# A change to a kernel

A Trainium2 kernel in Tile for eight cores. Each change is traced through the code before it is run; then its result is given, and at the end why.

## The inputs

From the reference program:

~~~python
kernel_name = 'mk_conv_seq_d2_conv_nchw256_492b0d'
~~~

The reference program's inputs, by name, type and shape, before any split over the cores:

~~~text
x: bfloat16 [16, 256, 32, 32]
L0_conv_w_qkv: bfloat16 [768, 256]
L0_conv_w_proj: bfloat16 [256, 256]
L0_conv_b_proj: bfloat16 [256]
L0_conv_g1: bfloat16 [256]
L0_conv_beta1: bfloat16 [256]
L0_conv_g2: bfloat16 [256]
L0_conv_beta2: bfloat16 [256]
L0_conv_w1: bfloat16 [1024, 256]
L0_conv_b1: bfloat16 [1024]
L0_conv_w2: bfloat16 [256, 1024]
L0_conv_b2: bfloat16 [256]
L1_conv_wf: bfloat16 [32, 256]
L1_conv_bf: bfloat16 [32]
L1_conv_wg: bfloat16 [32, 256]
L1_conv_bg: bfloat16 [32]
L1_conv_wh: bfloat16 [32, 256]
L1_conv_bh: bfloat16 [32]
L1_conv_wv: bfloat16 [256, 32]
L1_conv_bv: bfloat16 [256]
L1_conv_gamma: bfloat16 [1]
~~~

## The kernel

This version passes the check below. Lines that stand in the diff are not repeated here, as marked.

~~~python
from concourse import mybir
from concourse.masks import make_identity
from concourse.kernels.custom_comms.mesh import tile_mesh_allgather_device
F32 = mybir.dt.float32
F32R = mybir.dt.float32r
F16 = mybir.dt.float16
BF16 = mybir.dt.bfloat16
AF = mybir.ActivationFunctionType
OP = mybir.AluOpType
AX = mybir.AxisListType
SHIFT = 32.0
SCALE = 32.0 ** -0.5
def input_shard_spec():
    return {"x": (("core_a", "core_b", "hbm"), None, None, None)}
def kernel(tc, ins, outs):
    nc = tc.nc
    nc.scalar.preload_act_table_set("natural_log_exp_and_others")
    with (
        tc.sbuf_pool(name="const", bufs=1) as cp,
        tc.sbuf_pool(name="end", bufs=1) as ep,
        tc.psum_pool(name="ps", bufs=1) as pp,
    ):
# ... lines 23 to 29 stand in the diff
    for _ in g:
        pass
class Feed:
    def __init__(self, *gens):
        self.gens = list(gens)
    def step(self, n=1):
        for _ in range(n):
            while self.gens:
                try:
                    next(self.gens[0])
                    break
                except StopIteration:
                    self.gens.pop(0)
    def drain(self):
        while self.gens:
            self.step()
class Kernel:
    def __init__(self, tc, nc, ins, outs, cp, wp, pp):
        self.tc, self.nc, self.ins, self.out = tc, nc, ins, outs[0]
# ... lines 49 to 55 stand in the diff
        return self.wp.tile(shape, dt, name=tag, tag=tag, bufs=bufs)
    def ps_s(self):
# ... lines 58 to 67 stand in the diff
        drain(self.stats(0))
        self.wqkv([0, 2])
        drain(self.qk(0, 0))
# ... lines 71 to 85 stand in the diff
        self.wqkv([1, 3])
        yield
        yield from self.qk(0, 1)
    def rest1(self):
        self.vscale(1)
        for pr in range(3):
            yield from self.vproj(1, pr)
    def load(self):
        nc, ins, ct, wt = self.nc, self.ins, self.ct, self.wt
        na = wt("y", [128, 2048], BF16, 2)
        nc_ = wt("y", [128, 2048], BF16, 2)
        nb = wt("hr", [128, 4096], BF16, 1)
        def part(t, a, b, c):
            return t[:, a : a + b * c].rearrange("p (b c) -> p b c", b=b)
        self.wq_n = part(na, 0, 6, 256)
        self.wp_n = part(na, 1536, 2, 256)
        gb = part(nc_, 0, 4, 256)
        self.w1_n = part(nb, 0, 8, 256)
        self.w2_n = part(nb, 2048, 2, 1024)
        self.g1b, self.be1b, self.g2b, self.be2b = (gb[:, j, :] for j in range(4))
        self.x = [ct("x%d" % i, [128, 2, 1024], BF16) for i in range(2)]
        for k in range(2):
            nc.sync.dma_start(
                self.x[0][:, k, :], ins["x"][0, 128 * k : 128 * k + 128, :, :].rearrange("p a b -> p (a b)")
            )
        nc.scalar.dma_start(self.g1b, ins["L0_conv_g1"][:].partition_broadcast(128))
        for j in (0, 2, 4):
            nc.scalar.dma_start(
                self.wq_n[:, j : j + 2, :],
                ins["L0_conv_w_qkv"][128 * j : 128 * j + 256, :].rearrange("(j p) c -> p j c", p=128),
            )
        for t, n in ((self.be1b, "beta1"), (self.g2b, "g2"), (self.be2b, "beta2")):
            nc.sync.dma_start(t, ins["L0_conv_" + n][:].partition_broadcast(128))
        for k in range(2):
            nc.sync.dma_start(
                self.x[1][:, k, :], ins["x"][1, 128 * k : 128 * k + 128, :, :].rearrange("p a b -> p (a b)")
            )
        nc.sync.dma_start(self.wp_n, ins["L0_conv_w_proj"][:, :].rearrange("(j p) c -> p j c", p=128))
        nc.sync.dma_start(self.w1_n, ins["L0_conv_w1"][:, :].rearrange("(j p) c -> p j c", p=128))
        nc.sync.dma_start(self.w2_n, ins["L0_conv_w2"][:, :].rearrange("(j p) c -> p j c", p=128))
        self.wfgh_n = ct("wfgh_n", [32, 3, 256], BF16)
        for j, n in enumerate("fgh"):
            nc.sync.dma_start(self.wfgh_n[:, j, :], ins["L1_conv_w" + n][:, :])
        self.wv_n = ct("wv_n", [128, 2, 32], BF16)
        nc.sync.dma_start(self.wv_n[:], ins["L1_conv_wv"][:, :].rearrange("(j p) c -> p j c", p=128))
    def consts(self):
        nc, ct, ins = self.nc, self.ct, self.ins
        self.vinit()
        self.id32 = ct("id32", [128, 128], F32)
        make_identity(nc, self.id32[:])
        onesf = ct("onesf", [128, 128], F32)
        nc.vector.memset(onesf[:], 1.0 / 256.0)
        self.ones_b = ct("ones_b", [128, 128], BF16)
        nc.vector.tensor_copy(self.ones_b[:], onesf[:])
        self.ones_r = ct("ones_r", [128, 128], F32R)
        nc.vector.tensor_copy(self.ones_r[:], onesf[:])
        self.one1 = ct("one1", [128, 2], F32)
# ... lines 143 to 157 stand in the diff
        self.wqh = ct("wqh", [128, 2, 768], F16)
        self.wql = ct("wql", [128, 2, 768], F16)
        self.wmean = ct("wmean", [128, 6], F32)
    def wqkv(self, js):
        nc, wt = self.nc, self.wt
        for j in js:
            wg = wt("wg", [128, 256], F32, 2)
            m = self.wmean[:, j : j + 1]
            nc.vector.scalar_tensor_tensor(
                wg[:], self.wq_n[:, j, :], 1.0, self.g1b, op0=OP.mult, op1=OP.mult, accum_out=m
            )
            nc.vector.tensor_scalar(m, m, -1.0 / 256.0, None, op0=OP.mult)
            nc.vector.tensor_scalar(wg[:], wg[:], m, None, op0=OP.add)
            if j not in (2, 3):
                wb = wt("wb", [128, 256], F32, 1)
                nc.vector.scalar_tensor_tensor(
                    wb[:], self.wq_n[:, j, :], 1.0, self.be1b, op0=OP.mult, op1=OP.mult,
                    accum_out=self.bqkv[:, j : j + 1],
                )
            p = self.ps_f()
            for k in range(2):
                nc.tensor.transpose(p[:, 128 * k : 128 * k + 128], wg[:, 128 * k : 128 * k + 128], self.id32[:])
            pv = p[:, 0:256].rearrange("p (k c) -> p k c", k=2)
            cs = slice(128 * j, 128 * j + 128)
            nc.scalar.copy(self.wqh[:, :, cs], pv)
            nc.vector.tensor_tensor(self.wql[:, :, cs], pv, self.wqh[:, :, cs], op=OP.subtract)
    def prep2(self):
        nc, ct, wt = self.nc, self.ct, self.wt
        self.vf = ct("vf", [128, 32], F32)
        nc.vector.tensor_copy(self.vf[:], self.vecs[:])
        self.idb = ct("idb", [128, 128], BF16)
        nc.vector.tensor_copy(self.idb[:], self.id32[:])
        self.idr = ct("idr", [128, 128], F32R)
        nc.vector.tensor_copy(self.idr[:], self.id32[:])
        yield
        self.w1T = ct("w1T", [128, 2, 1024], F16)
        self.b1 = ct("b1", [128, 8], F32)
        m1 = ct("m1", [128, 8], F32)
        for j in range(8):
            wb = wt("wb", [128, 256], F32, 1)
            wg = wt("wg", [128, 256], F32, 2)
            nc.vector.scalar_tensor_tensor(
                wb[:], self.w1_n[:, j, :], 1.0, self.be2b, op0=OP.mult, op1=OP.mult, accum_out=self.b1[:, j : j + 1]
            )
            m = m1[:, j : j + 1]
            nc.vector.scalar_tensor_tensor(
                wg[:], self.w1_n[:, j, :], 1.0, self.g2b, op0=OP.mult, op1=OP.mult, accum_out=m
            )
            nc.vector.tensor_scalar(m, m, -1.0 / 256.0, None, op0=OP.mult)
            nc.vector.tensor_scalar(wg[:], wg[:], m, None, op0=OP.add)
            yield
            p = self.ps_f()
            for k in range(2):
                nc.tensor.transpose(p[:, 128 * k : 128 * k + 128], wg[:, 128 * k : 128 * k + 128], self.id32[:])
            nc.vector.tensor_copy(
                self.w1T[:, :, 128 * j : 128 * j + 128], p[:, 0:256].rearrange("p (k c) -> p k c", k=2)
            )
            yield
        nc.vector.tensor_tensor(self.b1[:], self.b1[:], self.vf[:, 2:10], op=OP.add)
        self.w2T = ct("w2T", [128, 8, 256], BF16)
        yield from self.trans_bf(self.w2_n, 2, 8, self.w2T)
        self.wpT = ct("wpT", [128, 2, 256], F32R)
        yield from self.trans_bf(self.wp_n, 2, 2, self.wpT)
        bv = ct("bv", [128, 2, 2], F32R)
        nc.vector.tensor_copy(bv[:], self.bqkv[:, 4:6].unsqueeze(2).to_broadcast([128, 2, 2]))
        self.bproj = ct("bproj", [128, 2], F32)
        for m in range(2):
            p = self.ps_f()
            for k in range(2):
# ... lines 227 to 233 stand in the diff
            for j in range(3):
                nc.tensor.transpose(
                    p[:, 96 * k + 32 * j : 96 * k + 32 * j + 32],
# ... lines 237 to 244 stand in the diff
        p = self.ps_f()
        for j in range(2):
            nc.tensor.transpose(p[0:32, 128 * j : 128 * j + 128], wvg[:, j, :], self.id32[:])
        self.wvT = ct("wvT", [32, 256], F32R)
        nc.vector.tensor_copy(self.wvT[:], p[0:32, 0:256])
        bh = ct("bh", [32, 2], F32R)
        nc.vector.tensor_copy(bh[:], self.vf[0:32, 16:17].to_broadcast([32, 2]))
        yield
        self.cb = ct("cb", [128, 2], F32)
        for m in range(2):
            p = self.ps_f()
            self.mm(p[:, 0:2], self.wvT[:, 128 * m : 128 * m + 128], bh[:])
            nc.vector.scalar_tensor_tensor(
                self.cb[:, m : m + 1], self.vf[:, 12 + m : 13 + m], self.vf[:, 17:18], p[:, 0:1],
                op0=OP.mult, op1=OP.add,
            )
            yield
    def trans_bf(self, src, nj, nk, dst):
        nc = self.nc
        for k0 in range(0, nk, 4):
            ks = min(4, nk - k0)
            p = self.ps_f(BF16)
            for k in range(ks):
                for j in range(nj):
                    c = 128 * (k * nj + j)
                    nc.tensor.transpose(
                        p[:, c : c + 128], src[:, j, 128 * (k0 + k) : 128 * (k0 + k) + 128], self.idb[:]
                    )
            nc.vector.tensor_copy(
                dst[:, k0 : k0 + ks, :], p[:, 0 : 128 * ks * nj].rearrange("p (k c) -> p k c", k=ks)
# ... lines 275 to 293 stand in the diff
        rs = self.rs[i] = wt("rstd", [128, 1024], F32, 2)
        for n in range(2):
            c = slice(512 * n, 512 * n + 512)
            sq = wt("sqh", [128, 2, 512], F32R, 1)
            for k in range(2):
                if i == 0:
# ... lines 300 to 306 stand in the diff
        x, rs = self.x[i], self.rs[i]
        qd, kd = [], []
        for a in range(2):
            qd.append(wt("qp", [128, 1024], F32R, 5))
            kd.append(wt("kp", [128, 1024], F32R, 5))
            self.q[i, 2 * g + a], self.k[i, 2 * g + a] = qd[a], kd[a]
        kk = wt("t4", [128, 1024], F32R, 4)
        hi = wt("t4", [128, 1024], F32R, 4)
        lo = wt("t4", [128, 1024], F32R, 4)
        t = wt("t4", [128, 1024], F32, 4)
        b = self.bqkv[:, g : g + 1]
        def spread(dst, row, src, eng):
            for a in range(2):
                for h in range(2):
                    p0 = 64 * a + 32 * h
# ... lines 322 to 343 stand in the diff
        for t in self.v:
            nc.gpsimd.memset(t[:].bitcast(F32), 0.0)
            nc.gpsimd.memset(t[:, :, 64:96].bitcast(F32), 1.0)
            nc.gpsimd.memset(t[:, :, 192:224].bitcast(F32), 1.0)
    def vscale(self, i):
        nc = self.nc
        rs = self.rs[i]
        pt = self.ps_f()
        for j in range(8):
            nc.tensor.matmul(
                pt[:, 2 * j : 2 * j + 2], rs[0:1, 128 * j : 128 * j + 128], self.one1[0:1, :], start=True, stop=True
            )
        self.rt = self.wt("rt", [128, 8, 2], F32, 1)
        nc.vector.tensor_copy(self.rt[:], pt[:, 0:16].rearrange("p (j c) -> p j c", j=8))
# ... lines 358 to 458 stand in the diff
        c = slice(512 * n, 512 * n + 512)
# ... lines 460 to 572 stand in the diff
        nc = self.nc
        ev = self.wt("ev", [128, 8, 2048], BF16, 1)
        for i in range(2):
            tile_mesh_allgather_device(
                self.tc, ev[:], self.ob[i][:].rearrange("p m n -> p (m n)"), "R p f -> S p R f",
                replica_groups=[list(range(8))],
            )
            for r in range(8):
                nc.sync.dma_start(
                    self.out[2 * r + i, :, :, :].rearrange("(m p) a b -> p m (a b)", p=128),
                    ev[:, r, :].rearrange("p (m n) -> p m n", m=2),
                )
~~~

## The check

Each version is built for the chip and then run in the instruction-level simulator with its race detector on. The run must end, and the outputs must be finite and agree with the reference within bounds. A version can fail by a data race, a semaphore race, a deadlock, NaN or inf, wrong values, a read of memory that it has not written, or a refusal by the build. The simulator fills memory that was never written with NaN and refuses most reads of bytes that still belong to an earlier tile. Tile gives a tile its slot at its first write; tiles of one tag take their slots in the order in which the code first writes them, while other ready work may be reordered; a deadlock over slots is found when the kernel is built. The race detector takes semaphore waits and drains, with what follows from them, as order. Queue order serves between TensorE's matmuls and transposes, except in the row-tile case below; on another engine it does not order a compute instruction's write after an earlier compute instruction's read, whatever the distance. It also counts as data races, when nothing orders them, two engines on one PSUM bank and 32-partition quadrant, reads included; two matmuls from different row tiles of one tiling mode into one bank and quadrant; and two Pool instructions in which different Q7 cores both read or both write the same 16 partitions, the cores being counted from each operand's start partition. A wait on an engine's compute instruction covers its earlier compute instructions. Most reads of SBUF or PSUM bytes last written under another tensor's name are refused, padding included.

## Change 1, to the kernel above

~~~diff
--- before.py
+++ after.py
@@ -23,7 +23,8 @@
         k = Kernel(tc, nc, ins, outs, cp, None, pp)
         k.ob = [ep.tile([128, 2, 1024], BF16, name="ob%d" % i) for i in range(2)]
         with tc.sbuf_pool(name="work", bufs=1) as k.wp:
-            k.build()
+            with tc.manual_schedule(engines={mybir.EngineType.PE}):
+                k.build()
         with tc.sbuf_pool(name="gat", bufs=1) as k.wp:
             k.gather()
 def drain(g):
@@ -49,7 +50,9 @@
         self.cp, self.wp, self.pp = cp, wp, pp
         self.q, self.k, self.rs = {}, {}, {}
         self.o, self.y, self.y2 = {}, {}, {}
-        self.fast_tail = False
+        self.fa, self.ga, self.hs = {}, {}, {}
+        self.units, self.wide, self.last = [], False, {}
+        self.count = self.drained = 0
     def ct(self, name, shape, dt):
         return self.cp.tile(shape, dt, name=name)
     def wt(self, tag, shape, dt, bufs):
@@ -58,10 +61,30 @@
         return self.pp.tile([128, 1024], F32, name="s", tag="s", bufs=2)
     def ps_a(self):
         return self.pp.tile([128, 1024], F32, name="acc", tag="acc", bufs=1)
+    def pair(self):
+        if self.wide:
+            t = self.ps_s()
+            return t[:, 0:512], t[:, 512:1024]
+        return self.ps_f()[:], self.ps_f()[:]
     def ps_f(self, dt=F32):
         return self.pp.tile([128, 512 if dt == F32 else 1024], dt, name="f", tag="f", bufs=2)
     def mm(self, out, l, r, start=True, stop=True):
         self.nc.tensor.matmul(out, l, r, start=start, stop=stop)
+    def mmr(self, out, l, r, p, start, stop):
+        key = (out.tensor.name, out.offset // 512)
+        if self.last.get(key, (p, 0))[0] != p and self.last[key][1] >= self.drained:
+            self.nc.tensor.drain()
+            self.drained = self.count
+        self.nc.tensor.matmul(out, l[p : p + 64], r[p : p + 64], start=start, stop=stop)
+        self.last[key] = (p, self.count)
+        self.count += 1
+    def mm2(self, o0, o1, t0, t1, start=True, stop=True):
+        n = len(t0)
+        for ph, (a, b, ta, tb) in enumerate(((o0, o1, t0, t1), (o1, o0, t1, t0))):
+            for j in range(n):
+                first, last = ph == 0 and j == 0 and start, ph == 1 and j == n - 1 and stop
+                for out, (l, r), p in ((a, ta[j], 0), (b, tb[j], 64)):
+                    self.mmr(out, l, r, p, first, last)
     def build(self):
         self.load()
         self.consts()
@@ -71,15 +94,27 @@
         self.wqkv([4, 5])
         self.vscale(0)
         drain(self.vproj(0, 0))
-        feed = Feed(self.rest0(), self.stats(1), self.qk(1, 0), self.prep2(), self.qk(1, 1), self.rest1())
-        feed2 = Feed(self.vproj(1, 3), self.ffn(0, 0), self.ffn(0, 1), self.l1(0))
-        feed3 = Feed(self.ffn(1, 0))
-        units = [(0, pr, qh) for pr in range(4) for qh in range(2)] + [(1, pr, qh) for qh in range(2) for pr in range(4)]
-        self.attention(units, feed, feed2, feed3)
-        feed3.drain()
-        self.fast_tail = True
-        drain(self.ffn(1, 1))
-        drain(self.l1(1))
+        f0 = Feed(self.rest0(), self.stats(1), self.qk(1, 0), self.prep2(), self.qk(1, 1), self.rest1())
+        f1 = Feed(self.vproj(1, 3), self.ffn(0, 0), self.ffn(0, 1), self.l1a(0))
+        f2 = Feed(self.l1c(0), self.ffn(1, 0))
+        with self.tc.manual_schedule(engines={mybir.EngineType.Activation}):
+            for pr in range(4):
+                self.group([(0, pr, 0), (0, pr, 1)])
+            self.group([(1, 0, 0), (1, 1, 0)])
+            self.group([(1, 2, 0), (1, 3, 0)])
+            self.group([(1, 0, 1), (1, 1, 1)])
+            self.group([(1, 2, 1), (1, 3, 1)])
+            n = len(self.units)
+            self.l1units(0, n - 16)
+            self.run({0: (f0, 1), 60: (f0, 99), 64: (f1, 2), n - 18: (f1, 99), n - 6: (f2, 2)})
+            f2.drain()
+            self.wide = True
+            drain(self.ffn(1, 1))
+            drain(self.l1a(1))
+            self.units = []
+            self.l1units(1, 0)
+            self.run({})
+            drain(self.l1c(1))
     def rest0(self):
         for pr in range(1, 4):
             yield from self.vproj(0, pr)
@@ -143,15 +178,17 @@
         nc.vector.memset(self.one1[:], 1.0)
         self.vecs = ct("vecs", [128, 32], BF16)
         v = self.vecs
-        nc.vector.memset(v[:], 0.0)
-        def col(c, n, k, p=128):
-            nc.gpsimd.dma_start(v[0:p, c : c + k], ins[n][:].rearrange("(j p) -> p j", p=p))
+        nc.gpsimd.memset(v[:], 0.0)
+        def col(c, n, k, p=128, p0=0):
+            nc.gpsimd.dma_start(v[p0 : p0 + p, c : c + k], ins[n][:].rearrange("(j p) -> p j", p=p))
         col(0, "L0_conv_b_proj", 2)
         col(2, "L0_conv_b1", 8)
         col(10, "L0_conv_b2", 2)
         col(12, "L1_conv_bv", 2)
-        col(14, "L1_conv_bf", 1, 32)
-        col(15, "L1_conv_bg", 1, 32)
+        for p0 in (0, 64):
+            nc.gpsimd.memset(v[p0 + 32 : p0 + 64, 15:16], 1.0)
+            col(14, "L1_conv_bf", 1, 32, p0)
+            col(15, "L1_conv_bg", 1, 32, p0)
         col(16, "L1_conv_bh", 1, 32)
         nc.gpsimd.dma_start(v[:, 17:18], ins["L1_conv_gamma"][:].partition_broadcast(128))
         self.bqkv = ct("bqkv", [128, 6], F32)
@@ -227,7 +264,8 @@
                 self.mm(p[:, 0:2], self.wpT[:, k, 128 * m : 128 * m + 128], bv[:, k, :], k == 0, k == 1)
             nc.vector.tensor_tensor(self.bproj[:, m : m + 1], p[:, 0:1], self.vf[:, m : m + 1], op=OP.add)
             yield
-        self.wfg = ct("wfg", [128, 2, 96], F32R)
+        self.wfg = ct("wfg", [128, 2, 2, 128], F32R)
+        nc.gpsimd.memset(self.wfg[:].bitcast(F32), 0.0)
         self.wh = ct("wh", [128, 2, 32], BF16)
         p = self.ps_f(BF16)
         for k in range(2):
@@ -237,8 +275,10 @@
                     self.wfgh_n[:, j, 128 * k : 128 * k + 128],
                     self.idb[0:32, 0:32],
                 )
-        nc.vector.tensor_copy(self.wfg[:], p[:, 0:192].rearrange("p (k c) -> p k c", k=2))
-        nc.vector.tensor_copy(self.wh[:], self.wfg[:, :, 64:96].bitcast(F32))
+        pv = p[:, 0:192].rearrange("p (k j c) -> p k j c", k=2, j=3)
+        for c in (0, 64):
+            nc.vector.tensor_copy(self.wfg[:, :, :, c : c + 32], pv[:, :, 0:2, :])
+        nc.vector.tensor_copy(self.wh[:], pv[:, :, 2, :])
         yield
         wvg = ct("wvg", [128, 2, 32], F32)
         nc.vector.tensor_scalar(wvg[:], self.wv_n[:], self.vf[:, 17:18], None, op0=OP.mult)
@@ -275,19 +315,19 @@
             )
             yield
     def rstd(self, xr, sq, r):
-        nc, wt = self.nc, self.wt
-        t = wt("lnt", [128, 512], F32, 2)
-        pm = self.ps_f()
-        for k in range(2):
-            self.mm(pm[:], self.ones_b[:], xr[:, k, :], k == 0, k == 1)
-        nc.scalar.activation(t[:], pm[:], AF.Square)
-        pv = self.ps_f()
-        for k in range(2):
-            self.mm(pv[:], self.ones_r[:], sq[:, k, :], k == 0, k == 1)
-        nc.vector.tensor_tensor(t[:], pv[:], t[:], op=OP.subtract)
+        nc = self.nc
+        t = self.wt("lnt", [128, 512], F32, 1)
+        pm, pv = self.pair()
+        self.mm2(
+            pm, pv, [(self.ones_b[:], xr[:, k, :]) for k in range(2)], [(self.ones_r[:], sq[:, k, :]) for k in range(2)]
+        )
+        yield
+        nc.scalar.activation(t[:], pm, AF.Square)
+        nc.vector.tensor_tensor(t[:], pv, t[:], op=OP.subtract)
         nc.vector.tensor_scalar(t[:], t[:], 0.0, 1e-5, op0=OP.max, op1=OP.add)
+        yield
         nc.scalar.activation(t[:], t[:], AF.Ln)
-        nc.scalar.activation(r[:], t[:], AF.Exp, scale=-0.5)
+        nc.scalar.activation(r, t[:], AF.Exp, scale=-0.5)
     def stats(self, i):
         nc, wt = self.nc, self.wt
         x = self.x[i]
@@ -300,7 +340,7 @@
                     nc.scalar.activation(sq[:, k, :], x[:, k, c], AF.Square)
                 else:
                     nc.gpsimd.tensor_tensor(sq[:, k, :], x[:, k, c], x[:, k, c], op=OP.mult)
-            self.rstd(x[:, :, c], sq, rs[:, c])
+            yield from self.rstd(x[:, :, c], sq, rs[:, c])
             yield
     def qk(self, i, g):
         nc, wt = self.nc, self.wt
@@ -322,22 +362,24 @@
                     eng.dma_start(
                         dst[a][64 * h + row : 64 * h + row + 32, :].bitcast(F32), src[p0 : p0 + 32, :].bitcast(F32)
                     )
+        p = self.proj_x(x, 256 + 128 * g)
+        yield
         for n in range(2):
             c = slice(512 * n, 512 * n + 512)
-            p = self.proj_x(x, 256 + 128 * g, n)
-            nc.vector.tensor_tensor(kk[:, c], p[:], rs[:, c], op=OP.mult)
-            yield
+            nc.vector.tensor_tensor(kk[:, c], p[n], rs[:, c], op=OP.mult)
         spread(kd, 0, kk, nc.sync)
         spread(kd, 32, kk, nc.gpsimd)
+        yield
+        p = self.proj_x(x, 128 * g)
+        yield
         for n in range(2):
             c = slice(512 * n, 512 * n + 512)
-            p = self.proj_x(x, 128 * g, n)
-            nc.vector.tensor_tensor(t[:, c], p[:], rs[:, c], op=OP.mult)
+            nc.vector.tensor_tensor(t[:, c], p[n], rs[:, c], op=OP.mult)
             nc.vector.tensor_scalar(hi[:, c], t[:, c], b, None, op0=OP.add)
             nc.vector.scalar_tensor_tensor(lo[:, c], t[:, c], b, hi[:, c].bitcast(F32), op0=OP.add, op1=OP.subtract)
-            yield
         spread(qd, 0, hi, nc.sync)
         spread(qd, 32, lo, nc.gpsimd)
+        yield
     def vinit(self):
         nc = self.nc
         self.v = [self.ct("v%d" % p, [128, 8, 224], F32R) for p in range(4)]
@@ -358,101 +400,145 @@
     def vproj(self, i, pr):
         nc = self.nc
         x = self.x[i]
-        p = self.ps_f()
-        for j in range(8):
-            n = 0
-            for w in (self.wqh, self.wql):
+        p = self.pair()
+        for j in range(4):
+            t = [
+                [
+                    (x[:, k, 512 * n + 128 * j : 512 * n + 128 * j + 128], w[:, k, 512 + 64 * pr : 576 + 64 * pr])
+                    for w in (self.wqh, self.wql) for k in range(2)
+                ]
+                for n in range(2)
+            ]
+            self.mm2(p[0][:, 64 * j : 64 * j + 64], p[1][:, 64 * j : 64 * j + 64], t[0], t[1])
+        yield
+        for n in range(2):
+            pv = p[n][:, 0:256].rearrange("p (j h c) -> p j h c", j=4, h=2)
+            for h in range(2):
+                nc.vector.tensor_tensor(
+                    self.v[pr][:, 4 * n : 4 * n + 4, 128 * h : 128 * h + 32], pv[:, :, h, :],
+                    self.rt[:, 4 * n : 4 * n + 4, 0:1].to_broadcast([128, 4, 32]), op=OP.mult,
+                )
+        yield
+    def proj_x(self, x, c0):
+        p = self.pair()
+        t = [
+            [(w[:, k, c0 : c0 + 128], x[:, k, 512 * n : 512 * n + 512]) for w in (self.wqh, self.wql) for k in range(2)]
+            for n in range(2)
+        ]
+        self.mm2(p[0], p[1], t[0], t[1])
+        return p
+    def group(self, subs):
+        g = {"subs": subs}
+        for kt in range(8):
+            for b in range(2):
+                self.units.append((g, kt, b))
+    def l1units(self, i, at):
+        g = {"l1": i}
+        self.units[at:at] = [(g, kt, None) for kt in range(8)]
+    def scores(self, u):
+        g, kt, b = u
+        t = self.ps_s()
+        ks = slice(128 * kt, 128 * kt + 128)
+        for h in range(2):
+            if b is None:
+                fa, ga = self.fa[g["l1"]], self.ga[g["l1"]]
+                l, r = ga[64 * h : 64 * h + 34, ks], fa[64 * h : 64 * h + 34, 512 * h : 512 * h + 512]
+            else:
+                i, pr, qh = g["subs"][b]
+                l = self.k[i, pr][64 * h : 64 * h + 64, ks]
+                r = self.q[i, pr][64 * h : 64 * h + 64, 512 * qh : 512 * qh + 512]
+            self.mm(t[:, 512 * h : 512 * h + 512], l, r)
+        return t
+    def av(self, g, kt, ps):
+        if kt == 0:
+            if "l1" in g:
+                self.l1acc = g["acc"] = [self.ps_f(), self.ps_f()]
+            else:
+                g["acc"] = self.ps_a()
+        if "l1" in g:
+            a = [t[0:64, :] for t in g["acc"]]
+            hs = self.hs[g["l1"]]
+            t = [(hs[:, kt, :], ps[0][:, 512 * n : 512 * n + 512]) for n in range(2)]
+            self.mm2(a[0], a[1], [t[0]], [t[1]], kt == 0, kt == 7)
+            return
+        a = [g["acc"][:, 512 * n : 512 * n + 512] for n in range(2)]
+        t = []
+        for b in range(2):
+            v = self.v[g["subs"][b][1]]
+            t.append([(v[:, kt, 96 * h : 96 * h + 128], ps[b][:, 512 * h : 512 * h + 512]) for h in range(2)])
+        for ph in range(2):
+            for h in range(2):
+                for b, p in ((ph, 0), (1 - ph, 64)):
+                    l, r = t[b][h]
+                    self.mmr(
+                        a[b], l, r, p,
+                        kt == 0 and ph == 0 and h == 0, kt == 7 and ph == 1 and h == 1,
+                    )
+            if ph == 0:
+                yield
+        if kt == 7:
+            self.later += [self.finish(g)]
+    def av_pieces(self, u, ps):
+        r = self.av(u[0], u[1], ps)
+        return r
+    def run(self, feeds):
+        nc, units = self.nc, self.units
+        self.later = []
+        s = {0: self.scores(units[0])}
+        p, work, feed = {}, [], (None, 0)
+        for n, u in enumerate(units):
+            feed = feeds.get(n, feed)
+            if feed[1] == 99:
+                feed[0].drain()
+                feed = (None, 0)
+            if n + 1 < len(units):
+                s[n + 1] = self.scores(units[n + 1])
+            self.pieces(work, 1)
+            l1 = u[2] is None
+            p[n] = self.wt("p", [128, 1024], F32R, 5)
+            if l1:
+                nc.scalar.activation(p[n][:], s.pop(n)[:], AF.Exp)
+                work.append((n, self.av(u[0], u[1], [p.pop(n)]), 1))
+            else:
+                nc.scalar.activation(p[n][:], s.pop(n)[:], AF.Exp, bias=-SHIFT, scale=SCALE)
+                if u[2] == 1:
+                    work.append((n, self.av(u[0], u[1], [p.pop(n - 1), p.pop(n)]), 2))
+            for g in list(self.later):
+                if next(g, 1):
+                    self.later.remove(g)
+            if feed[0] is not None:
+                feed[0].step(feed[1])
+        while work:
+            self.pieces(work, 1)
+        for g in self.later:
+            drain(g)
+    def pieces(self, work, k):
+        if not work:
+            return
+        n, gen, left = work[0]
+        if next(gen, 1):
+            work.pop(0)
+    def finish(self, g):
+        nc, wt = self.nc, self.wt
+        acc = g["acc"]
+        for i, pr, qh in g["subs"]:
+            if (i, 0) not in self.o:
                 for k in range(2):
-                    self.mm(
-                        p[:, 64 * j : 64 * j + 64], x[:, k, 128 * j : 128 * j + 128],
-                        w[:, k, 512 + 64 * pr : 576 + 64 * pr], n == 0, n == 3,
-                    )
-                    n += 1
-            if j == 3:
-                yield
-        pv = p[:].rearrange("p (j h c) -> p j h c", j=8, h=2)
-        for h in range(2):
-            nc.vector.tensor_tensor(
-                self.v[pr][:, :, 128 * h : 128 * h + 32], pv[:, :, h, :],
-                self.rt[:, :, 0:1].to_broadcast([128, 8, 32]), op=OP.mult,
-            )
-        yield
-    def proj_x(self, x, c0, n):
-        p = self.ps_f()
-        c = 0
-        for w in (self.wqh, self.wql):
-            for k in range(2):
-                self.mm(p[:], w[:, k, c0 : c0 + 128], x[:, k, 512 * n : 512 * n + 512], c == 0, c == 3)
-                c += 1
-        return p
-    def attention(self, groups, feed, feed2, feed3):
-        nc, wt = self.nc, self.wt
-        units = [(g, kt) for g in groups for kt in range(8)]
-        s, p, acc = {}, {}, {}
-        def scores(n):
-            (i, pr, qh), kt = units[n]
-            t = s[n] = self.ps_s()
-            for h in range(2):
-                b = 64 * h
-                self.mm(
-                    t[:, 512 * h : 512 * h + 512],
-                    self.k[i, pr][b : b + 64, 128 * kt : 128 * kt + 128],
-                    self.q[i, pr][b : b + 64, 512 * qh : 512 * qh + 512],
-                )
-        def av(n):
-            g, kt = units[n]
-            i, pr, qh = g
-            if kt == 0:
-                acc[g] = self.ps_a()
-            a = acc[g]
-            for h in range(2):
-                for r in range(2):
-                    self.mm(
-                        a[:, 512 * r : 512 * r + 512],
-                        self.v[pr][64 * r : 64 * r + 64, kt, 96 * h : 96 * h + 128],
-                        p[n][64 * r : 64 * r + 64, 512 * h : 512 * h + 512],
-                        kt == 0 and h == 0, kt == 7 and h == 1,
-                    )
-            if kt == 7:
-                self.finish(g, a)
-        scores(0)
-        for n in range(len(units)):
-            if n + 1 < len(units):
-                i1 = units[n + 1][0][0]
-                if i1 == 1 and units[n][0][0] == 0:
-                    feed.drain()
-                scores(n + 1)
-            if n:
-                av(n - 1)
-            p[n] = wt("p", [128, 1024], F32R, 3)
-            nc.scalar.activation(p[n][:], s[n][:], AF.Exp, bias=-SHIFT, scale=SCALE)
-            i = units[n][0][0]
-            if i == 0:
-                feed.step()
-            else:
-                if n > 66:
-                    feed2.step()
-                if n == 96:
-                    feed2.drain()
-                if n > 98:
-                    feed3.step()
-        av(len(units) - 1)
-    def finish(self, g, acc):
-        nc, wt = self.nc, self.wt
-        i, pr, qh = g
-        if (i, 0) not in self.o:
-            for k in range(2):
-                self.o[i, k] = wt("ot", [128, 1024], F32R, 2)
-        t = wt("at", [128, 512], F32, 2)
-        nc.vector.tensor_copy(t[:], acc[:, 0:512])
-        nc.vector.tensor_tensor(t[:], acc[:, 512:1024], t[:], op=OP.add)
-        rl = wt("rl", [128, 512], F32, 2)
+                    self.o[i, k] = wt("ot", [128, 1024], F32R, 2)
+        t = wt("at", [128, 1024], F32, 1)
+        for b in range(2):
+            nc.vector.tensor_copy(t[:, 512 * b : 512 * b + 512], acc[:, 512 * b : 512 * b + 512])
+        nc.vector.tensor_scalar(t[64:128, :], t[64:128, :], 2.0**-62, 2.0**62, op0=OP.max, op1=OP.min)
+        yield
+        yield
+        rl = wt("rl", [128, 1024], F32, 1)
         nc.scalar.activation(rl[64:128, :], t[64:128, :], AF.Ln)
         nc.scalar.activation(rl[0:64, :], rl[64:128, :], AF.Exp, scale=-1.0)
-        b = 64 * (pr % 2)
-        nc.vector.tensor_tensor(
-            self.o[i, pr // 2][b : b + 64, 512 * qh : 512 * qh + 512], t[0:64, :], rl[0:64, :], op=OP.mult
-        )
+        for b, (i, pr, qh) in enumerate(g["subs"]):
+            cs, r0 = slice(512 * b, 512 * b + 512), 64 * (pr % 2)
+            nc.vector.tensor_tensor(
+                self.o[i, pr // 2][r0 : r0 + 64, 512 * qh : 512 * qh + 512], t[0:64, cs], rl[0:64, cs], op=OP.mult
+            )
     def ffn(self, i, n):
         nc, wt = self.nc, self.wt
         x = self.x[i]
@@ -460,113 +546,122 @@
         if n == 0:
             self.y2[i] = wt("y2", [128, 2, 1024], F32R, 1)
         y = wt("y", [128, 2, 512], F32, 2)
-        yr = wt("yr", [128, 2, 512], BF16, 1)
+        yr = wt("yb", [128, 2, 512], BF16, 1)
         sq = wt("sqh", [128, 2, 512], F32R, 1)
+        p = self.pair()
+        t = [[(self.wpT[:, k, 128 * m : 128 * m + 128], self.o[i, k][:, c]) for k in range(2)] for m in range(2)]
+        self.mm2(p[0], p[1], t[0], t[1])
+        yield
         for m in range(2):
-            p = self.ps_f()
-            for k in range(2):
-                self.mm(p[:], self.wpT[:, k, 128 * m : 128 * m + 128], self.o[i, k][:, c], k == 0, k == 1)
             nc.vector.scalar_tensor_tensor(
-                y[:, m, :], p[:], self.bproj[:, m : m + 1], x[:, m, c], op0=OP.add, op1=OP.add
-            )
-            nc.gpsimd.tensor_copy(yr[:, m, :], y[:, m, :])
+                y[:, m, :], p[m], self.bproj[:, m : m + 1], x[:, m, c], op0=OP.add, op1=OP.add
+            )
+            (nc.vector if self.wide else nc.gpsimd).tensor_copy(yr[:, m, :], y[:, m, :])
+        yield
+        for m in range(2):
             nc.scalar.activation(sq[:, m, :], y[:, m, :], AF.Square)
-            yield
+        yield
         rs = wt("rstdh", [128, 512], F32, 1)
-        self.rstd(yr, sq, rs)
-        yh = wt("yh", [128, 2, 512], F16, 1)
+        yield from self.rstd(yr, sq, rs[:])
+        yh = wt("yb", [128, 2, 512], F16, 1)
         for m in range(2):
             nc.vector.tensor_tensor(yh[:, m, :], y[:, m, :], rs[:], op=OP.mult)
         yield
         hr = wt("hr", [128, 8, 512], F16, 1)
-        for f in range(8):
-            p = self.ps_f()
-            for k in range(2):
-                self.mm(p[:], self.w1T[:, k, 128 * f : 128 * f + 128], yh[:, k, :], k == 0, k == 1)
-            if f % 2:
-                nc.scalar.activation(hr[:, f, :], p[:], AF.Relu, bias=self.b1[:, f : f + 1])
-            else:
-                nc.vector.tensor_scalar(hr[:, f, :], p[:], self.b1[:, f : f + 1], 0.0, op0=OP.add, op1=OP.max)
-            yield
+        for f in range(0, 8, 2):
+            p = self.pair()
+            t = [[(self.w1T[:, k, 128 * (f + e) : 128 * (f + e) + 128], yh[:, k, :]) for k in range(2)] for e in range(2)]
+            self.mm2(p[0], p[1], t[0], t[1])
+            yield
+            nc.scalar.activation(hr[:, f, :], p[0], AF.Relu, bias=self.b1[:, f : f + 1])
+            nc.vector.tensor_scalar(hr[:, f + 1, :], p[1], self.b1[:, f + 1 : f + 2], 0.0, op0=OP.add, op1=OP.max)
+        yield
         y2 = self.y2[i]
+        p = self.pair()
+        for f in range(0, 8, 2):
+            t = [[(self.w2T[:, f + e, 128 * m : 128 * m + 128], hr[:, f + e, :]) for e in range(2)] for m in range(2)]
+            self.mm2(p[0], p[1], t[0], t[1], f == 0, f == 6)
+            yield
         for m in range(2):
-            p = self.ps_f()
-            for f in range(8):
-                self.mm(p[:], self.w2T[:, f, 128 * m : 128 * m + 128], hr[:, f, :], f == 0, f == 7)
-                if f in (1, 3, 5):
-                    yield
             nc.vector.scalar_tensor_tensor(
-                y2[:, m, c], p[:], self.vf[:, 10 + m : 11 + m], y[:, m, :], op0=OP.add, op1=OP.add
-            )
-            yield
-    def ps_l(self):
-        if self.fast_tail:
-            return self.pp.tile([128, 512], F32, name="s", tag="s", bufs=2)
-        return self.ps_f()
-    def l1(self, i):
+                y2[:, m, c], p[m], self.vf[:, 10 + m : 11 + m], y[:, m, :], op0=OP.add, op1=OP.add
+            )
+        yield
+    def l1a(self, i):
         nc, wt = self.nc, self.wt
         y2 = self.y2[i]
         y2b = wt("hr", [128, 2, 1024], BF16, 1)
-        nc.gpsimd.tensor_copy(y2b[:], y2[:].bitcast(F32))
-        fa = wt("t4", [34, 1024], F32R, 4)
-        ga = wt("t4", [34, 1024], F32R, 4)
-        nc.gpsimd.memset(ga[32:34, :].bitcast(F32), 1.0)
-        for n in range(2):
-            c = slice(512 * n, 512 * n + 512)
-            for j, d in ((0, fa), (1, ga)):
-                p = self.ps_l()
-                for k in range(2):
-                    self.mm(p[0:32, :], self.wfg[:, k, 32 * j : 32 * j + 32], y2[:, k, c], k == 0, k == 1)
-                nc.vector.tensor_scalar(d[0:32, c], p[0:32, :], self.vf[0:32, 14 + j : 15 + j], None, op0=OP.add)
-            yield
+        for m in range(2):
+            (nc.vector if self.wide else nc.gpsimd).tensor_copy(y2b[:, m, :], y2[:, m, :].bitcast(F32))
+        fa = self.fa[i] = wt("t4", [128, 1024], F32R, 4)
+        ga = self.ga[i] = wt("t4", [128, 1024], F32R, 4)
+        for j, d in ((0, fa), (1, ga)):
+            p = self.pair()
+            t = [[(self.wfg[:, k, j, :], y2[:, k, 512 * n : 512 * n + 512]) for k in range(2)] for n in range(2)]
+            self.mm2(p[0], p[1], t[0], t[1])
+            yield
+            for n in range(2):
+                nc.vector.tensor_scalar(
+                    d[:, 512 * n : 512 * n + 512], p[n], self.vf[:, 14 + j : 15 + j], None, op0=OP.add
+                )
+        hs = self.hs[i] = wt("hs", [128, 8, 64], F32R, 1)
+        nc.gpsimd.memset(hs[:, :, 32:64].bitcast(F32), 1.0)
+        yield
         mx = wt("mx", [128, 8, 2], F32, 1)
         for j in range(8):
-            for n in range(2):
-                p = self.ps_l()
-                self.mm(p[:], fa[0:32, 128 * j : 128 * j + 128], ga[0:32, 512 * n : 512 * n + 512])
-                nc.vector.reduce_max(mx[:, j, n : n + 1], p[:], axis=AX.X)
-            yield
-        hs = wt("hs", [128, 8, 64], F32R, 1)
-        nc.gpsimd.memset(hs[:, :, 32:64].bitcast(F32), 1.0)
-        p = self.ps_f()
-        for j in range(8):
-            for k in range(2):
-                self.mm(p[:, 32 * j : 32 * j + 32], y2b[:, k, 128 * j : 128 * j + 128], self.wh[:, k, :], k == 0, k == 1)
-        nc.vector.tensor_copy(hs[:, :, 0:32], p[:, 0:256].rearrange("p (j c) -> p j c", j=8))
-        yield
+            p = self.pair()
+            for h in range(2):
+                r = slice(64 * h, 64 * h + 32)
+                self.mm(p[h], fa[r, 128 * j : 128 * j + 128], ga[r, 512 * h : 512 * h + 512])
+            yield
+            for h in range(2):
+                nc.vector.reduce_max(mx[:, j, h : h + 1], p[h], axis=AX.X)
+        p = self.pair()
+        for j in range(4):
+            t = [[(y2b[:, k, 512 * n + 128 * j : 512 * n + 128 * j + 128], self.wh[:, k, :]) for k in range(2)] for n in range(2)]
+            self.mm2(p[0][:, 32 * j : 32 * j + 32], p[1][:, 32 * j : 32 * j + 32], t[0], t[1])
+        yield
+        for n in range(2):
+            nc.vector.tensor_copy(hs[:, 4 * n : 4 * n + 4, 0:32], p[n][:, 0:128].rearrange("p (j c) -> p j c", j=4))
         mhl = wt("mhl", [128, 8, 2], F32R, 1)
         nc.vector.tensor_tensor(mx[:, :, 0], mx[:, :, 0], mx[:, :, 1], op=OP.max)
         nc.vector.tensor_scalar(mhl[:, :, 0], mx[:, :, 0], -1.0, None, op0=OP.mult)
         nc.vector.scalar_tensor_tensor(
             mhl[:, :, 1], mx[:, :, 0], -1.0, mhl[:, :, 0].bitcast(F32), op0=OP.mult, op1=OP.subtract
         )
-        for n in range(2):
-            p = self.ps_l()
-            for j in range(4):
-                self.mm(p[0:2, 128 * j : 128 * j + 128], mhl[:, 4 * n + j, :], self.idr[:])
-            nc.vector.tensor_copy(fa[32:34, 512 * n : 512 * n + 512], p[0:2, :])
-        yield
+        yield
+        p = self.pair()
+        for j in range(4):
+            c = slice(128 * j, 128 * j + 128)
+            self.mm2(p[0][0:2, c], p[1][0:2, c], [(mhl[:, j, :], self.idr[:])], [(mhl[:, 4 + j, :], self.idr[:])])
+        yield
+        for n in range(2):
+            c = slice(512 * n, 512 * n + 512)
+            nc.vector.tensor_copy(fa[32:34, c], p[n][0:2, :])
+            nc.vector.tensor_copy(fa[96:98, c], p[n][0:2, :])
+        yield
+    def l1c(self, i):
+        nc, wt = self.nc, self.wt
+        y2 = self.y2[i]
+        acc = self.l1acc
         rl = wt("t4", [64, 1024], F32, 4)
         xn = wt("t4", [32, 1024], F32R, 4)
         for n in range(2):
             c = slice(512 * n, 512 * n + 512)
-            acc = self.ps_f()
-            for kt in range(8):
-                s = self.ps_l()
-                self.mm(s[:], ga[:, 128 * kt : 128 * kt + 128], fa[:, c])
-                pt = wt("p1", [128, 512], F32R, 2)
-                nc.scalar.activation(pt[:], s[:], AF.Exp)
+            nc.scalar.activation(rl[32:64, c], acc[n][32:64, :], AF.Ln)
+            nc.scalar.activation(rl[0:32, c], rl[32:64, c], AF.Exp, scale=-1.0)
+            nc.vector.tensor_tensor(xn[:, c], acc[n][0:32, :], rl[0:32, c], op=OP.mult)
+            if not self.wide:
                 yield
-                self.mm(acc[0:64, :], hs[:, kt, :], pt[:], kt == 0, kt == 7)
-            nc.scalar.activation(rl[32:64, c], acc[32:64, :], AF.Ln)
-            nc.scalar.activation(rl[0:32, c], rl[32:64, c], AF.Exp, scale=-1.0)
-            nc.vector.tensor_tensor(xn[:, c], acc[0:32, :], rl[0:32, c], op=OP.mult)
-            yield
+        for n in range(2):
+            c = slice(512 * n, 512 * n + 512)
+            p = self.pair()
             for m in range(2):
-                p = self.ps_l()
-                self.mm(p[:], self.wvT[:, 128 * m : 128 * m + 128], xn[:, c])
+                self.mm(p[m], self.wvT[:, 128 * m : 128 * m + 128], xn[:, c])
+            yield
+            for m in range(2):
                 nc.vector.scalar_tensor_tensor(
-                    self.ob[i][:, m, c], p[:], self.cb[:, m : m + 1], y2[:, m, c].bitcast(F32), op0=OP.add, op1=OP.add
+                    self.ob[i][:, m, c], p[m], self.cb[:, m : m + 1], y2[:, m, c].bitcast(F32), op0=OP.add, op1=OP.add
                 )
             yield
     def gather(self):
~~~

### Trace

1. Hunks in order.
- `kernel`: `build` under `manual_schedule` for PE.
- `__init__`: new dicts, `units`, `wide`, `last`, `count`, `drained`.
- `pair`, `mmr`, `mm2`: 64-row halves of two PSUM banks, with PE drains.
- `build`: three feeds, groups, `l1units`, `run`.
- `consts`: Pool memsets on `vecs`, biases also at partition 64.
- `prep2`: `wfg` becomes [128,2,2,128].
- `rstd`, `stats`, `qk`, `vproj`, `proj_x`: pairs, with yields between matmul and reader.
- `attention` replaced by `group`, `scores`, `av`, `run`, `pieces`, `finish`; tag `p` 5 buffers, `at` and `rl` one wide buffer each.
- `ffn`: pairs, `yr` and `yh` share tag `yb`. `l1` split into `l1a`, units and `l1c`.

2. PSUM: `s` has 2 buffers of 2 banks, `acc` 2 banks, `f` 2 banks, eight in all. `pair` takes both `f` slots, or one `s` tile once `wide`.

3. Does `mm2` ever put two row tiles on one bank unordered? With n=2, phase 0 issues o0 rows 0 and o1 rows 64, twice. Phase 1 starts with o1 rows 0: `self.last[key][0]` is 64 and its count is not below `drained`, so `self.nc.tensor.drain()` runs. Next, o0 rows 64 finds a last count below `drained` and needs no second drain. Both outputs get all 128 rows; `start` is set once per bank and column block. Were tile names shared, the key would only merge and drain more often. Closed by the `mmr` condition.

4. Is `start` in a column loop harmful? In `vproj`, block j+1 clears the bank's bits only after block j has finished both phases. The Trainium skill's PSUM page says that the bits are cleared and not the data, so block j stays intact.

5. `vecs`: `nc.gpsimd.memset(v[:], 0.0)` then `memset(v[p0 + 32 : p0 + 64, 15:16], 1.0)`. Core 2 writes partitions 32-47 first and core 0 then, counted from the start partition. This overlap is a write after write on one tile, which the framework tracks and orders with semaphores. Rows 32-63 and 96-127 of column 15 become 1, column 14 stays 0, and zero `wfg` columns make `fa` 0 and `ga` 1 there; the 34-row L1 scores need the 1 in `ga`.

6. SBUF per partition. Constants with 32-byte padding, the four `v` tiles included, come to 61408, and `ob` adds 8192, giving 69600. Work: y 8192, hr 8192, wg 2048, wb 1024, rstd 8192, sqh 4096, qp 20480, kp 20480, t4 16384, rt 64, p 20480, lnt 2048, ot 8192, at 4096, rl 4096, y2 8192, yb 2048, rstdh 2048, hs 2048, mx and mhl 128: 142528. Sum 212128 against about 212,800 (about 208 KiB). It fits by about 700 bytes, tight but under.

7. Unit numbering. Eight groups of 16 give n=128. `l1units(0, 112)` inserts 112..119, so the list holds 136. Pair-0 units are 0-15, pair 1 16-31, pair 2 32-47, pair 3 48-63. Feed keys: 0, 60, 64, 110, 122.

8. `run`, first trips. n=0: scores(0), scores(1), no work. n=1: pair (0,1) appended after `pieces`. n=2: `pieces` runs phase 0 and meets the `yield`. n=3: phase 1 runs, the generator ends, then (2,3) is appended. So the pair ending at odd unit u has phase 0 at u+1 and phase 1 at u+2.

9. Is `v[0..2]` overwritten early by `rest1`? f0 yields about 11 for `rest0`, 6 for `stats(1)`, 4 for `qk(1, 0)`, about 26 for `prep2`, 4 for `qk(1, 1)`; `vproj(1, 0)` starts near n=51. Pair 2's last `av` is at n=49. No overwrite.

10. Is `v[3]` overwritten early by f1? Unit 63 is appended at n=63; phase 0 runs at n=64, and phase 1 at n=65. At n=64 `feed` becomes (f1, 2), so `feed[0].step(feed[1])` advances `vproj(1, 3)` twice: first matmuls up to the first `yield`, then the `tensor_tensor` writes into `self.v[pr]`, kt 4..7 included, up to the second. At n=65 phase 1 issues matmuls from `v[:, kt, 96 * h : 96 * h + 128]` with kt=7 of the same tile, for subs (0,3,0) and (0,3,1). In traced order the write comes before that read, so batch 0 takes batch 1's values for 64 keys per query half. This is a fault of values.

11. Who writes `o[0,1]` rows 64-127 before `ffn(0, 0)` reads them? `finish` for pair 3 is appended to `later` at n=65, at the end of phase 1. Its first `next`, at n=65, copies `acc` and clamps, up to the first `yield`; n=66 reaches the second `yield`; n=67 does Ln, Exp and the multiply into `self.o[i, pr // 2][r0 : r0 + 64, ...]` with r0=64.

12. f1 at n=65: the third step finds `vproj(1, 3)` exhausted, pops it and enters `ffn(0, 0)`. Up to its first `yield` that emits `self.mm2(p[0], p[1], t[0], t[1])` with `self.o[i, k][:, c]`, k=1 and c=0:512. In `mmr`, `r[p : p + 64]` at p=64 reads `o[0,1][64:128, 0:512]`. Pair 2 wrote only rows 0-63 of that tile; pair 3's write is two trips later. Nothing else writes these rows.

13. Can scheduling save it? Dependencies follow traced order: the matmul has no writer for these bytes, and the later multiply becomes a write after that read, held behind it. PE is also fixed in written order. So the read comes before the write on every schedule. Tag `ot` has two slots, and `o[0,0]` and `o[0,1]` are their first occupants, so those bytes hold the simulator's NaN fill and then poison `y`, `rstd` and the rest of batch 0.

14. Remaining places. The L1 accumulator: units 112..119 run their `av` at n=114..121, and `l1c(0)` starts at n=122, so it is complete. `fa`, `ga` and `hs` are ready by the drain at n=110. `y2[1]` comes after `l1c(0)` in f2. The second `ffn(0, 1)` starts near n=73, after n=67, and would read written rows. Slot order for `p` holds: at most five live.

15. Weighing. The stale `v[3]` is certain but gives only wrong numbers. The unwritten `o[0,1]` rows are also certain on every schedule and reach the simulator as never-written memory at the `ffn(0, 0)` projection, which ranks first. The forecast is a failure by a read of unwritten bytes, with NaN as its visible form if the simulator reports only that.

Verdict before the run: it reads memory that it has not written, or goes out of bounds (chance of passing: 5 in 100).

### Result

The version read memory that it had not written, or went out of bounds.

~~~text
concourse.bass_interp.WorkerFailure: Worker process crashed during simulation: 1 (exit code 1), 2 (exit code 1), 3 (exit code 1), 4 (exit code 1), 5 (exit code 1), 6 (exit code 1), 7 (exit code 1), 8 (exit code 1)
Worker 1 raised RuntimeError: Attempt to read data for sbuf tensor ot_956 (id: 85) accessed memory that's uninitialized
(The other workers' errors are in this exception's `raised`, and on stderr.)
~~~

## Why change 1 failed

Another version passed the same check. Against the failing version:

~~~diff
--- before.py
+++ after.py
@@ -106,7 +106,7 @@
             self.group([(1, 2, 1), (1, 3, 1)])
             n = len(self.units)
             self.l1units(0, n - 16)
-            self.run({0: (f0, 1), 60: (f0, 99), 64: (f1, 2), n - 18: (f1, 99), n - 6: (f2, 2)})
+            self.run({0: (f0, 1), 60: (f0, 99), 70: (f1, 2), n - 18: (f1, 99), n - 6: (f2, 2)})
             f2.drain()
             self.wide = True
             drain(self.ffn(1, 1))
@@ -121,9 +121,13 @@
         self.wqkv([1, 3])
         yield
         yield from self.qk(0, 1)
+    def gate(self, n):
+        while self.n < n:
+            yield
     def rest1(self):
         self.vscale(1)
         for pr in range(3):
+            yield from self.gate(16 * pr + 22)
             yield from self.vproj(1, pr)
     def load(self):
         nc, ins, ct, wt = self.nc, self.ins, self.ct, self.wt
@@ -487,8 +491,10 @@
         s = {0: self.scores(units[0])}
         p, work, feed = {}, [], (None, 0)
         for n, u in enumerate(units):
+            self.n = n
             feed = feeds.get(n, feed)
             if feed[1] == 99:
+                self.n = 999
                 feed[0].drain()
                 feed = (None, 0)
             if n + 1 < len(units):
~~~

The feed table starts f1 too early: `64: (f1, 2)`. Pair 3's last unit is 63. Its `av` generator runs phase 0 at n=64 and phase 1 at n=65, where `finish` joins `later`. `finish` yields at n=65 and n=66 and multiplies into `self.o[i, pr // 2][r0 : r0 + 64, ...]` only at n=67. Meanwhile f1's two steps at n=64 consume `vproj(1, 3)`, and its third, at n=65, enters `ffn(0, 0)`. There `mm2` reads `self.o[i, k][:, c]`, k=1, rows 64-127, which nothing has written. The message names only `ot_956`. Tiles of tag `ot` are read only by the projection in `ffn`, and every other `ffn` call comes after its rows are written, so this matmul is the reader.

The rule comes from the code (no writer precedes the read as traced) and from the check (unwritten memory is refused).

The first hunk's `70: (f1, 2)` moves `ffn(0, 0)` to n=71, four trips after the write, and cures it. The gates in the other hunks never hold here: f0 reaches them at n=51, 53 and 55, past 22, 38 and 54. The old kernel called `self.finish(g, a)` inside `av(63)`, at n=64, and stepped `feed2` only for `n > 66`.

A chip would multiply by leftover SBUF bytes, so it would be harmed (not run). The second fault, `v[3]` rewritten at n=64 before phase 1 reads it at n=65, is gone too: at 70 that read is past.

The trace in hindsight. Steps 11 and 12 decided it: the multiply falls at n=67, the reading matmul at n=65. Recounted, f0's 51 yields put `vproj(1, 0)` at n=51, `ffn(0, 1)` starts at n=73, the space sum is 212128, and the L1 `av` trips are 114 to 121.

No step that the verdict rests on is false. The end of step 13 goes too far: the read was refused, so no NaN went on to poison `y` and `rstd`.

The result settles step 15's doubt: the simulator refused the read, and no NaN was reported. Step 10's `v[3]` fault follows from the code, and its matmuls come before the refused read in written order, but the run stopped before any output was compared; the passing version lacks it. Step 13's claim that PE keeps written order under `manual_schedule` rests on a guess about the builder, but the verdict needs only that the write comes later in the code.

To carry over. When a rewrite turns an immediate finish into a generator with yields, count the trip of its final write and compare it with the first trip at which the interleaved feed reads that tile or rewrites one still being read.
